# A change to a kernel

A Trainium2 kernel in raw Bass. Each change is traced through the code before it is run; then its result is given, and at the end why.

## The inputs

From the reference program:

~~~python
kernel_name = 'mk_adj_preln_d1_adj_r2_c4dc38'
_drawn_inputs = setup_inputs
def setup_inputs(seed: int=0):
    np.random.seed(seed)
    _w = jnp.asarray
    def _rec_inputs():
        import jax
        import jax.numpy as jnp
        _gk = jax.random.key(seed)
        x = 7.22e-05 + 1 * jax.random.normal(jax.random.fold_in(_gk, 1), (64, 128, 128), jnp.float32)
        _w = (1.0 + jnp.arange(128, dtype=jnp.float32)) ** (-0.5)
        _w = _w / _w.mean()
        _pij = jnp.clip(0.0625 * _w[:, None] * _w[None, :], 0.0, 1.0)
        _a = jax.random.uniform(jax.random.fold_in(_gk, 2), (64, 128, 128)) < _pij
        _af = _a.astype(jnp.float32)
        adj = _af
        _nm = jnp.ones((64, 128), dtype=bool)
        nodemask = jnp.where(_nm, 1.0, 0.0).astype(jnp.float32)
        return (x, adj, nodemask)
    x, adj, nodemask = _rec_inputs()
    def _L0_gnn_setup():
        import jax, jax.numpy as jnp
        import numpy as np
        B, N, D, C, L = (64, 256, 128, 128, 5)
        EDGE_P = 0.02
        def _gru_cell(m, h, w_ih, w_hh, b_ih, b_hh):
            gi = m @ w_ih.T + b_ih
            gh = h @ w_hh.T + b_hh
            i_r, i_z, i_n = jnp.split(gi, 3, axis=-1)
            h_r, h_z, h_n = jnp.split(gh, 3, axis=-1)
            r = jax.nn.sigmoid(i_r + h_r)
            z = jax.nn.sigmoid(i_z + h_z)
            n = jnp.tanh(i_n + r * h_n)
            return (1.0 - z) * n + z * h
        key = jax.random.key(seed)
        ks = jax.random.split(key, 8)
        x = jax.random.normal(ks[0], (B, N, D), dtype=jnp.float32)
        adj = (jax.random.uniform(ks[1], (B, N, N)) < EDGE_P).astype(jnp.float32)
        mask = jnp.ones((B, N), dtype=jnp.float32)
        s = 1.0 / np.sqrt(C).astype(np.float32)
        weight = jax.random.uniform(ks[2], (L, C, C), minval=-s, maxval=s, dtype=jnp.float32)
        w_ih = jax.random.uniform(ks[3], (3 * C, C), minval=-s, maxval=s, dtype=jnp.float32)
        w_hh = jax.random.uniform(ks[4], (3 * C, C), minval=-s, maxval=s, dtype=jnp.float32)
        b_ih = jax.random.uniform(ks[5], (3 * C,), minval=-s, maxval=s, dtype=jnp.float32)
        b_hh = jax.random.uniform(ks[6], (3 * C,), minval=-s, maxval=s, dtype=jnp.float32)
        return dict(x=x, adj=adj, mask=mask, weight=weight, w_ih=w_ih, w_hh=w_hh, b_ih=b_ih, b_hh=b_hh)
    _L0_gnn_all = _L0_gnn_setup()
    _L0_gnn_in = {k: v for k, v in _L0_gnn_all.items() if k in ('weight', 'w_ih', 'w_hh', 'b_ih', 'b_hh')}
    del _L0_gnn_all
    return {'x': x, 'adj': adj, 'nodemask': nodemask, 'L0_gnn_weight': _L0_gnn_in['weight'], 'L0_gnn_w_ih': _L0_gnn_in['w_ih'], 'L0_gnn_w_hh': _L0_gnn_in['w_hh'], 'L0_gnn_b_ih': _L0_gnn_in['b_ih'], 'L0_gnn_b_hh': _L0_gnn_in['b_hh']}
def setup_inputs(seed=0):
    import zlib
    import numpy as np
    out = dict(_drawn_inputs(seed))
    spreads = {}
    factors = {}
    for name, (base, spread) in spreads.items():
        noise = np.random.default_rng([zlib.crc32(name.encode()), seed]).standard_normal(out[name].shape)
        drawn = base * np.exp(spread * noise) if base else spread * noise
        out[name] = jnp.asarray(drawn.astype(out[name].dtype))
    for name, factor in factors.items():
        out[name] = (out[name] * factor).astype(out[name].dtype)
    return out
~~~

## The kernel

This version passes the check below.

~~~python
from contextlib import ExitStack
import concourse.bass as bass
from concourse import mybir
ALU = mybir.AluOpType
ACT = mybir.ActivationFunctionType
AX = mybir.AxisListType
F32 = mybir.dt.float32
F16 = mybir.dt.float16
I32 = mybir.dt.int32
P = 128
TG = 4
TILE = TG * P
GATES = 3
CG = GATES * P
EPS = 1e-05
GROUP = 4
RING = 2 * GROUP
EXPONENT = 0x7F800000
TOP = 2.0 ** 14
def gnn_kernel(nc, x, adj, maskT, fold_lhs, w_ihT, w_hhT, bias_ih, bias_hh, ident, out):
    B = x.shape[0]
    L = fold_lhs.shape[1]
    TILES = B // TG
    LAST = L - 1
    units = [(g * GROUP + s, l) for g in range(TILES // GROUP) for l in range(L) for s in range(GROUP)]
    N = len(units)
    at = {u: K for K, u in enumerate(units)}
    inner = [sum(l < LAST for _, l in units[:K + 1]) for K in range(N)]
    outer = [sum(l == LAST for _, l in units[:K + 1]) for K in range(N)]
    x_t = x.rearrange("(t g) n d -> t n g d", g=TG)
    adj_t = adj.rearrange("(t g) i j -> t i g j", g=TG)
    out_t = out.rearrange("(t g) n d -> t n g d", g=TG)
    with ExitStack() as ctx:
        def sb(name, shape, dt=F32):
            return ctx.enter_context(nc.sbuf_tensor(name, shape, dt))
        def bank(name):
            return ctx.enter_context(nc.psum_tensor(name, [P, TILE], F32))
        def sem(name):
            return ctx.enter_context(nc.semaphore(name))
        x_all = sb("x_all", [P, TILES, TILE])
        adj_in = sb("adj_in", [P, GROUP, TILE])
        mask_sb = sb("mask_sb", [P, B])
        ident_sb = sb("ident_sb", [P, P])
        ones = sb("ones", [P, P])
        fold_in = sb("fold_in", [P, L * P])
        wih_sb = sb("wih_sb", [P, CG])
        whh_sb = sb("whh_sb", [P, CG])
        table_warm = sb("table_warm", [P, 1])
        u_hi = sb("u_hi", [P, CG], F16)
        u_lo = sb("u_lo", [P, CG], F16)
        v_hi = sb("v_hi", [P, L, CG], F16)
        v_lo = sb("v_lo", [P, L, CG], F16)
        b_ih = sb("b_ih", [P, GATES])
        b_hh = sb("b_hh", [P, GATES])
        b_sum = sb("b_sum", [P, GATES])
        b_hn = sb("b_hn", [P, 1])
        w_max = sb("w_max", [P, 3])
        w_bound = sb("w_bound", [P, 2])
        top = sb("top", [P, 1])
        power = sb("power", [P, 1], I32)
        unscale = sb("unscale", [P, 1])
        scale = sb("scale", [P, 1])
        bn = sb("bn", [P, TG, 6])
        mean_var = sb("mean_var", [P, 2, TG, 2])
        var_eps = sb("var_eps", [P, 2, TG])
        eps = sb("eps", [P, TG])
        neg_half = sb("neg_half", [P, TG])
        rstd = sb("rstd", [P, 2, TG])
        h0 = sb("h0", [P, GROUP, TILE])
        a = sb("a", [P, RING, TILE], F16)
        h = sb("h", [P, RING, TILE])
        hp = sb("hp", [P, RING, 2 * TILE], F16)
        nat = ctx.enter_context(nc.sbuf_tensor("nat", [P, RING, 2 * TG, P], F16))
        s_hi = sb("s_hi", [P, 2, TILE], F16)
        s_lo = sb("s_lo", [P, 2, TILE], F16)
        r = sb("r", [P, TILE])
        z = sb("z", [P, 2, TILE])
        rhn = sb("rhn", [P, TILE])
        n = sb("n", [P, 2, TILE])
        diff = sb("diff", [P, 2, TILE])
        zdiff = sb("zdiff", [P, 2, TILE])
        ps_r, ps_z, ps_hn, ps_in = bank("ps_r"), bank("ps_z"), bank("ps_hn"), bank("ps_in")
        ps_s, ps_t, ps_f, ps_v = bank("ps_s"), bank("ps_t"), bank("ps_f"), bank("ps_v")
        x_loaded = [sem(f"x_loaded{i}") for i in range(RING)]
        adj_loaded = [sem(f"adj_loaded{i}") for i in range(GROUP)]
        nat_loaded = [sem(f"nat_loaded{i}") for i in range(RING)]
        stored = sem("stored")
        whh_loaded, wih_loaded, fold_loaded = sem("whh_loaded"), sem("wih_loaded"), sem("fold_loaded")
        bias_loaded, mask_loaded, ident_loaded = sem("bias_loaded"), sem("mask_loaded"), sem("ident_loaded")
        consts_set, w_max_done, bound_mm, top_done = sem("consts_set"), sem("w_max_done"), sem("bound_mm"), sem("top_done")
        w_bound_done, power_done, unscale_done, scale_done = sem("w_bound_done"), sem("power_done"), sem("unscale_done"), sem("scale_done")
        bias_done, u_hi_done, u_lo_done = sem("bias_done"), sem("u_hi_done"), sem("u_lo_done")
        v_mm, v_hi_done, v_lo_done = sem("v_mm"), sem("v_hi_done"), sem("v_lo_done")
        bn_done, aggr_done, var_done, rstd_done = sem("bn_done"), sem("aggr_done"), sem("var_done"), sem("rstd_done")
        h0_done, a_done, t_mm = sem("h0_done"), sem("a_done"), sem("t_mm")
        nat_hi_init, nat_lo_init = sem("nat_hi_init"), sem("nat_lo_init")
        h_hi_init, h_lo_init = sem("h_hi_init"), sem("h_lo_init")
        s_mm, r_mm, z_mm, in_mm, f_mm = sem("s_mm"), sem("r_mm"), sem("z_mm"), sem("in_mm"), sem("f_mm")
        s_hi_done, s_lo_done = sem("s_hi_done"), sem("s_lo_done")
        r_done, z_done, n_done = sem("r_done"), sem("z_done"), sem("n_done")
        rhn_done, npre_done, h_done = sem("rhn_done"), sem("npre_done"), sem("h_done")
        diff_done, zdiff_done, out_done = sem("diff_done"), sem("zdiff_done"), sem("out_done")
        h_hi_done, h_lo_done = sem("h_hi_done"), sem("h_lo_done")
        def block_of(tile_ap, q):
            return tile_ap[:, q * P:(q + 1) * P]
        def h_hi(t):
            return hp[:, t % RING, 0:TILE]
        def h_lo(t):
            return hp[:, t % RING, TILE:2 * TILE]
        def nat_hi(t):
            return nat[:, t % RING, 0:TG].rearrange("p g c -> p (g c)")
        def nat_lo(t):
            return nat[:, t % RING, TG:2 * TG].rearrange("p g c -> p (g c)")
        def prepared_at(K):
            g, l, j = K // (L * GROUP), K // GROUP % L, K % GROUP
            i = l - 1 if g == 0 else l
            t = (g + 1) * GROUP + i
            return (t, j) if 0 <= i < GROUP and t < TILES else (None, j)
        block = ctx.enter_context(nc.Block())
        @block.sync
        def _(sp):
            def load_x(t):
                sp.dma_start(x_all[:, t].rearrange("p (g d) -> p g d", g=TG), x_t[t]).then_inc(x_loaded[t % RING], 16)
            def load_adj(t):
                if t >= GROUP:
                    sp.wait_ge(a_done, t - GROUP + 1)
                sp.dma_start(adj_in[:, t % GROUP].rearrange("p (g d) -> p g d", g=TG), adj_t[t]).then_inc(
                    adj_loaded[t % GROUP], 16)
            def transpose(K):
                t = units[K][0]
                sp.wait_ge(h_lo_done, inner[K])
                sp.dma_start_transpose(nat[:, t % RING], hp[:, t % RING]).then_inc(nat_loaded[t % RING], 16)
            def store(K):
                t = units[K][0]
                sp.wait_ge(out_done, outer[K])
                sp.dma_start(out_t[t], x_all[:, t].rearrange("p (g d) -> p g d", g=TG)).then_inc(stored, 16)
            for t in range(GROUP):
                load_x(t)
                load_adj(t)
            for t in range(GROUP, 2 * GROUP):
                load_x(t)
                load_adj(t)
            for K in range(1, N + 3):
                if K - 1 < N and units[K - 1][1] < LAST:
                    transpose(K - 1)
                if K < N:
                    t, j = prepared_at(K)
                    if t is not None and j == 3 and t + GROUP < TILES:
                        sp.wait_ge(x_loaded[(t + GROUP) % RING], 16 * ((t + GROUP) // RING))
                        load_x(t + GROUP)
                        load_adj(t + GROUP)
                if K >= 3 and units[K - 3][1] == LAST:
                    store(K - 3)
            sp.wait_ge(stored, 16 * TILES)
        @block.tensor
        def _(pe):
            def three(ps, w_hi, w_lo, m_hi, m_lo, start, stop):
                nc.tensor.matmul(ps[:], w_hi, m_hi, start=start, stop=False)
                nc.tensor.matmul(ps[:], w_hi, m_lo, start=False, stop=False)
                return nc.tensor.matmul(ps[:], w_lo, m_hi, start=False, stop=stop)
            def h_product(K, k, ps):
                t = units[K][0]
                three(ps, block_of(u_hi, k), block_of(u_lo, k), h_hi(t), h_lo(t), True, k == 2)
            def h_products(K):
                t, l = units[K]
                if l == 0:
                    pe.wait_ge(h_lo_init, t + 1)
                else:
                    pe.wait_ge(h_lo_done, inner[at[t, l - 1]])
                if K:
                    pe.wait_ge(r_done, K)
                h_product(K, 0, ps_r)
                if K:
                    pe.wait_ge(z_done, K)
                h_product(K, 1, ps_z)
                if K:
                    pe.wait_ge(rhn_done, K)
                h_product(K, 2, ps_hn)
            def s_product(K, k, ps):
                t, l = units[K]
                return three(ps, block_of(v_hi[:, l], k), block_of(v_lo[:, l], k),
                             s_hi[:, K % 2], s_lo[:, K % 2], k == 2, True)
            def aggregate(K):
                t, l = units[K]
                if l == 0:
                    pe.wait_ge(nat_lo_init, t + 1)
                    pe.wait_ge(a_done, t + 1)
                else:
                    pe.wait_ge(nat_loaded[t % RING], 16 * (t // RING * LAST + l))
                if K:
                    pe.wait_ge(s_lo_done, K)
                for q in range(TG):
                    a_q = block_of(a[:, t % RING], q)
                    nc.tensor.matmul(block_of(ps_s, q), block_of(nat_hi(t), q), a_q, start=True, stop=False)
                    last = nc.tensor.matmul(block_of(ps_s, q), block_of(nat_lo(t), q), a_q, start=False, stop=True)
                last.then_inc(s_mm, 1)
            def transpose_first(t):
                pe.wait_ge(h0_done, t + 1)
                if t:
                    pe.wait_ge(h_hi_init, t)
                for q in range(TG):
                    last = nc.tensor.transpose(block_of(ps_t, q), block_of(h0[:, t % GROUP], q), ident_sb[:])
                last.then_inc(t_mm, 1)
            def transpose_last(K):
                t = units[K][0]
                pe.wait_ge(h_done, K + 1)
                if outer[K] > 1:
                    pe.wait_ge(out_done, outer[K] - 1)
                for q in range(TG):
                    last = nc.tensor.transpose(block_of(ps_f, q), block_of(h[:, t % RING], q), ident_sb[:])
                last.then_inc(f_mm, 1)
            def fold(l):
                if l:
                    pe.wait_ge(v_lo_done, l)
                nc.tensor.matmul(ps_v[:, 0:CG], block_of(fold_in, l), wih_sb[:], start=True, stop=True).then_inc(v_mm, 1)
            def first():
                pe.wait_ge(consts_set, 3)
                pe.wait_ge(w_bound_done, 1)
                nc.tensor.matmul(ps_f[:, 0:2], ones[:], w_bound[:], start=True, stop=True).then_inc(bound_mm, 1)
                fold(0)
                pe.wait_ge(ident_loaded, 16)
                transpose_first(0)
                aggregate(0)
                pe.wait_ge(u_lo_done, 1)
            first()
            for K in range(N):
                h_products(K)
                pe.wait_ge(s_lo_done, K + 1)
                if K % GROUP == 0 and K < L * GROUP:
                    pe.wait_ge(v_lo_done, units[K][1] + 1)
                s_product(K, 0, ps_r).then_inc(r_mm, 1)
                s_product(K, 1, ps_z).then_inc(z_mm, 1)
                if K < GROUP - 1:
                    transpose_first(K + 1)
                if K >= 2 and units[K - 2][1] == LAST:
                    transpose_last(K - 2)
                if K + 1 < N:
                    aggregate(K + 1)
                if K:
                    pe.wait_ge(n_done, K)
                s_product(K, 2, ps_in).then_inc(in_mm, 1)
                if K < LAST:
                    fold(K + 1)
                t, j = prepared_at(K)
                if t is not None and j == 3:
                    transpose_first(t)
            transpose_last(N - 2)
            transpose_last(N - 1)
        @block.scalar
        def _(act):
            def natural_high(t):
                act.wait_ge(h0_done, t + 1)
                nc.scalar.activation(nat_hi(t), h0[:, t % GROUP], ACT.Relu).then_inc(nat_hi_init, 1)
            def transposed_high(t):
                act.wait_ge(t_mm, t + 1)
                nc.scalar.activation(h[:, t % RING], ps_t[:], ACT.Relu)
                nc.scalar.activation(h_hi(t), ps_t[:], ACT.Relu).then_inc(h_hi_init, 1)
            def s_high(K):
                act.wait_ge(s_mm, K + 1)
                nc.scalar.copy(s_hi[:, K % 2], ps_s[:]).then_inc(s_hi_done, 1)
            def gate_r(K):
                act.wait_ge(r_mm, K + 1)
                if K:
                    act.wait_ge(rhn_done, K)
                nc.scalar.activation(r[:], ps_r[:], ACT.Sigmoid, bias=b_sum[:, 0:1], scale=unscale[:, 0:1]).then_inc(r_done, 1)
            def gate_z(K):
                act.wait_ge(z_mm, K + 1)
                if K >= 2:
                    act.wait_ge(zdiff_done, K - 1)
                nc.scalar.activation(z[:, K % 2], ps_z[:], ACT.Sigmoid, bias=b_sum[:, 1:2], scale=unscale[:, 0:1]).then_inc(z_done, 1)
            def gate_n(K):
                act.wait_ge(npre_done, K + 1)
                if K >= 2:
                    act.wait_ge(h_done, K - 1)
                nc.scalar.activation(n[:, K % 2], ps_in[:], ACT.Tanh, bias=b_ih[:, 2:3], scale=unscale[:, 0:1]).then_inc(n_done, 1)
            def state_high(K):
                act.wait_ge(h_done, K + 1)
                t = units[K][0]
                nc.scalar.copy(h_hi(t), h[:, t % RING]).then_inc(h_hi_done, 1)
            def v_high(l):
                act.wait_ge(v_mm, l + 1)
                nc.scalar.activation(v_hi[:, l], ps_v[:, 0:CG], ACT.Copy, scale=scale[:, 0:1]).then_inc(v_hi_done, 1)
            def first():
                act.dma_start(whh_sb[:], w_hhT).then_inc(whh_loaded, 16)
                act.dma_start(wih_sb[:], w_ihT).then_inc(wih_loaded, 16)
                act.dma_start(fold_in[:].rearrange("p (l d) -> p l d", l=L), fold_lhs).then_inc(fold_loaded, 16)
                act.wait_ge(consts_set, 2)
                nc.scalar.activation(table_warm[:], eps[:, 0:1], ACT.Sigmoid)
                natural_high(0)
                transposed_high(0)
                act.wait_ge(whh_loaded, 16)
                act.wait_ge(scale_done, 1)
                nc.scalar.activation(u_hi[:], whh_sb[:], ACT.Copy, scale=scale[:, 0:1]).then_inc(u_hi_done, 1)
                v_high(0)
                s_high(0)
                natural_high(1)
                act.wait_ge(bias_done, 2)
            first()
            for K in range(N):
                gate_r(K)
                gate_z(K)
                if K < GROUP - 1:
                    transposed_high(K + 1)
                if K + 1 < N:
                    s_high(K + 1)
                if K < GROUP - 2:
                    natural_high(K + 2)
                if K < LAST:
                    v_high(K + 1)
                gate_n(K)
                t, j = prepared_at(K)
                if t is not None and j == 2:
                    natural_high(t)
                if t is not None and j == 3:
                    transposed_high(t)
                if K and units[K - 1][1] < LAST:
                    state_high(K - 1)
        @block.vector
        def _(dve):
            def moments(t):
                dve.wait_ge(x_loaded[t % RING], 16 * (t // RING + 1))
                if t:
                    dve.wait_ge(aggr_done, t)
                for q in range(TG):
                    last = nc.vector.bn_stats(bn[:, q], block_of(x_all[:, t], q))
                last.then_inc(bn_done, 1)
            def aggregate(t):
                dve.wait_ge(bn_done, t + 1)
                if t >= 2:
                    dve.wait_ge(h0_done, t - 1)
                for q in range(TG):
                    last = nc.vector.bn_aggr(mean_var[:, t % 2, q], bn[:, q])
                last.then_inc(aggr_done, 1)
            def natural_low(t):
                dve.wait_ge(nat_hi_init, t + 1)
                nc.vector.scalar_tensor_tensor(out=nat_lo(t), in0=h0[:, t % GROUP], scalar=0.0, in1=nat_hi(t),
                                               op0=ALU.max, op1=ALU.subtract).then_inc(nat_lo_init, 1)
            def transposed_low(t):
                dve.wait_ge(h_hi_init, t + 1)
                nc.vector.tensor_tensor(h_lo(t), h[:, t % RING], h_hi(t), ALU.subtract).then_inc(h_lo_init, 1)
            def s_low(K):
                dve.wait_ge(s_hi_done, K + 1)
                nc.vector.tensor_tensor(s_lo[:, K % 2], ps_s[:], s_hi[:, K % 2], ALU.subtract).then_inc(s_lo_done, 1)
            def r_times_hn(K):
                dve.wait_ge(r_done, K + 1)
                nc.vector.scalar_tensor_tensor(out=rhn[:], in0=ps_hn[:], scalar=b_hn[:, 0:1], in1=r[:],
                                               op0=ALU.add, op1=ALU.mult).then_inc(rhn_done, 1)
            def n_input(K):
                dve.wait_ge(in_mm, K + 1)
                dve.wait_ge(rhn_done, K + 1)
                nc.vector.tensor_tensor(ps_in[:], ps_in[:], rhn[:], ALU.add).then_inc(npre_done, 1)
            def new_state(K):
                t = units[K][0]
                dve.wait_ge(zdiff_done, K + 1)
                nc.vector.tensor_tensor(h[:, t % RING], n[:, K % 2], zdiff[:, K % 2], ALU.add).then_inc(h_done, 1)
            def state_low(K):
                t = units[K][0]
                dve.wait_ge(h_hi_done, inner[K])
                nc.vector.tensor_tensor(h_lo(t), h[:, t % RING], h_hi(t), ALU.subtract).then_inc(h_lo_done, 1)
            def final(K):
                t = units[K][0]
                if outer[K] == 1:
                    dve.wait_ge(mask_loaded, 16)
                dve.wait_ge(f_mm, outer[K])
                for q in range(TG):
                    x_q = block_of(x_all[:, t], q)
                    last = nc.vector.scalar_tensor_tensor(
                        out=x_q, in0=block_of(ps_f, q), scalar=mask_sb[:, t * TG + q:t * TG + q + 1],
                        in1=x_q, op0=ALU.mult, op1=ALU.add)
                last.then_inc(out_done, 1)
            def v_low(l):
                dve.wait_ge(v_hi_done, l + 1)
                nc.vector.scalar_tensor_tensor(out=v_lo[:, l], in0=ps_v[:, 0:CG], scalar=scale[:, 0:1], in1=v_hi[:, l],
                                               op0=ALU.mult, op1=ALU.subtract).then_inc(v_lo_done, 1)
            def weight_scale():
                dve.wait_ge(whh_loaded, 16)
                nc.vector.tensor_reduce(w_bound[:, 0:1], whh_sb[:], AX.X, ALU.max, apply_absolute_value=True)
                dve.wait_ge(wih_loaded, 16)
                nc.vector.tensor_reduce(w_max[:, 0:1], wih_sb[:], AX.X, ALU.max, apply_absolute_value=True)
                dve.wait_ge(fold_loaded, 16)
                nc.vector.tensor_reduce(w_max[:, 1:2], fold_in[:], AX.X, ALU.max,
                                        apply_absolute_value=True).then_inc(w_max_done, 1)
                dve.wait_ge(w_max_done, 1)
                nc.vector.tensor_tensor(w_bound[:, 1:2], w_max[:, 0:1], w_max[:, 1:2], ALU.mult).then_inc(w_bound_done, 1)
            def scale_from_bound():
                dve.wait_ge(bound_mm, 1)
                nc.vector.tensor_reduce(top[:], ps_f[:, 0:2], AX.X, ALU.max).then_inc(top_done, 1)
                dve.wait_ge(top_done, 1)
                nc.vector.tensor_scalar(power[:], top[:].bitcast(I32), EXPONENT, None, ALU.bitwise_and).then_inc(power_done, 1)
                dve.wait_ge(power_done, 1)
                nc.vector.tensor_scalar(unscale[:], power[:].bitcast(F32), 1.0 / TOP, 2.0 ** -100, ALU.mult,
                                        ALU.max).then_inc(unscale_done, 1)
                dve.wait_ge(unscale_done, 1)
                nc.vector.reciprocal(scale[:], unscale[:]).then_inc(scale_done, 1)
            def u_low():
                dve.wait_ge(u_hi_done, 1)
                nc.vector.scalar_tensor_tensor(out=u_lo[:], in0=whh_sb[:], scalar=scale[:, 0:1], in1=u_hi[:],
                                               op0=ALU.mult, op1=ALU.subtract).then_inc(u_lo_done, 1)
            def biases():
                dve.wait_ge(bias_loaded, 32)
                nc.vector.tensor_tensor(b_sum[:], b_ih[:], b_hh[:], ALU.add).then_inc(bias_done, 1)
                nc.vector.tensor_scalar(b_hn[:], b_hh[:, 2:3], scale[:, 0:1], None, ALU.mult).then_inc(bias_done, 1)
            def first():
                moments(0)
                aggregate(0)
                weight_scale()
                moments(1)
                aggregate(1)
                scale_from_bound()
                natural_low(0)
                transposed_low(0)
                u_low()
                dve.wait_ge(scale_done, 1)
                biases()
                v_low(0)
                s_low(0)
                natural_low(1)
                dve.wait_ge(bias_done, 2)
            first()
            for K in range(N + 1):
                if K < N:
                    if K < GROUP - 2:
                        moments(K + 2)
                        aggregate(K + 2)
                    r_times_hn(K)
                    if K < GROUP - 1:
                        transposed_low(K + 1)
                    n_input(K)
                    if K + 1 < N:
                        s_low(K + 1)
                    if K < LAST:
                        v_low(K + 1)
                if K:
                    new_state(K - 1)
                if K < N:
                    if K < GROUP - 2:
                        natural_low(K + 2)
                    t, j = prepared_at(K)
                    if t is not None and j == 0:
                        moments(t)
                    if t is not None and j == 1:
                        aggregate(t)
                    if t is not None and j == 3:
                        natural_low(t)
                        transposed_low(t)
                if K >= 2 and units[K - 2][1] == LAST:
                    final(K - 2)
                if K and units[K - 1][1] < LAST:
                    state_low(K - 1)
            final(N - 1)
        @block.gpsimd
        def _(pool):
            def inverse_std(t):
                pool.wait_ge(aggr_done, t + 1)
                if t >= 2:
                    pool.wait_ge(h0_done, t - 1)
                nc.gpsimd.tensor_tensor(var_eps[:, t % 2], mean_var[:, t % 2, :, 1], eps[:], ALU.add).then_inc(var_done, 1)
                pool.wait_ge(var_done, t + 1)
                nc.gpsimd.tensor_tensor(rstd[:, t % 2], var_eps[:, t % 2], neg_half[:], ALU.pow).then_inc(rstd_done, 1)
            def layernorm(t):
                pool.wait_ge(rstd_done, t + 1)
                if t >= GROUP:
                    pool.wait_ge(nat_lo_init, t - GROUP + 1)
                    pool.wait_ge(t_mm, t - GROUP + 1)
                for q in range(TG):
                    last = nc.gpsimd.tensor_scalar(block_of(h0[:, t % GROUP], q), block_of(x_all[:, t], q),
                                                   mean_var[:, t % 2, q, 0:1], rstd[:, t % 2, q:q + 1],
                                                   ALU.subtract, ALU.mult)
                last.then_inc(h0_done, 1)
            def adjacency(t):
                pool.wait_ge(adj_loaded[t % GROUP], 16 * (t // GROUP + 1))
                if t >= RING:
                    pool.wait_ge(s_mm, at[t - RING, LAST] + 1)
                nc.gpsimd.tensor_scalar(a[:, t % RING], adj_in[:, t % GROUP], 0.0, 0.0, ALU.is_equal, ALU.is_equal).then_inc(a_done, 1)
            def change(K):
                t = units[K][0]
                pool.wait_ge(n_done, K + 1)
                if K >= 2:
                    pool.wait_ge(h_done, K - 1)
                nc.gpsimd.tensor_tensor(diff[:, K % 2], h[:, t % RING], n[:, K % 2], ALU.subtract).then_inc(diff_done, 1)
                pool.wait_ge(diff_done, K + 1)
                nc.gpsimd.tensor_tensor(zdiff[:, K % 2], z[:, K % 2], diff[:, K % 2], ALU.mult).then_inc(zdiff_done, 1)
            def first():
                nc.gpsimd.memset(eps[:], EPS).then_inc(consts_set, 1)
                nc.gpsimd.memset(neg_half[:], -0.5).then_inc(consts_set, 1)
                nc.gpsimd.memset(ones[:], 1.0).then_inc(consts_set, 1)
                pool.dma_start(ident_sb[:], ident).then_inc(ident_loaded, 16)
                pool.dma_start(b_ih[:], bias_ih).then_inc(bias_loaded, 16)
                pool.dma_start(b_hh[:], bias_hh).then_inc(bias_loaded, 16)
                pool.dma_start(mask_sb[:], maskT).then_inc(mask_loaded, 16)
                pool.wait_ge(consts_set, 2)
                for t in range(GROUP):
                    inverse_std(t)
                    layernorm(t)
                    adjacency(t)
            first()
            for K in range(N):
                change(K)
                t, j = prepared_at(K)
                if t is not None and j == 1:
                    inverse_std(t)
                    layernorm(t)
                if t is not None and j == 2:
                    adjacency(t)
def kernel(x, adj, nodemask, L0_gnn_weight, L0_gnn_w_ih, L0_gnn_w_hh, L0_gnn_b_ih, L0_gnn_b_hh):
    import numpy as np
    import concourse.bacc as bacc
    from concourse.bass_utils import run_bass_kernel_spmd
    nc = bacc.Bacc("TRN2", target_bir_lowering=False, num_devices=1)
    laid_out = {
        "x": np.asarray(x),
        "adj": np.asarray(adj),
        "maskT": np.asarray(nodemask).T,
        "fold_lhs": np.asarray(L0_gnn_weight).transpose(2, 0, 1),
        "w_ihT": np.asarray(L0_gnn_w_ih).T,
        "w_hhT": np.asarray(L0_gnn_w_hh).T,
        "bias_ih": np.asarray(L0_gnn_b_ih).reshape(GATES, P).T,
        "bias_hh": np.asarray(L0_gnn_b_hh).reshape(GATES, P).T,
        "ident": np.eye(P, dtype=np.float32),
    }
    arrays, args = {}, []
    for name, a in laid_out.items():
        a = np.ascontiguousarray(a)
        arrays[f"in_{name}"] = a
        args.append(nc.dram_tensor(f"in_{name}", a.shape, mybir.dt.from_np(a.dtype), kind="ExternalInput").ap())
    out = nc.dram_tensor("out_0", np.asarray(x).shape, F32, kind="ExternalOutput").ap()
    gnn_kernel(nc, *args, out)
    r = run_bass_kernel_spmd(nc, [arrays], core_ids=[0])
    return r.results[0]["out_0"]
~~~

## The check

Each version is built for the chip and then run in the instruction-level simulator with its race detector on. The run must end, and the outputs must be finite and agree with the reference within bounds. A version can fail by a data race, a semaphore race, a deadlock, NaN or inf, wrong values, a read of memory that it has not written, or a refusal by the build. The simulator fills memory that was never written with NaN and refuses most reads of bytes that still belong to an earlier tile.

## Change 1, to the kernel above

~~~diff
--- before.py
+++ after.py
@@ -41,6 +41,7 @@
         adj_in = sb("adj_in", [P, GROUP, TILE])
         mask_sb = sb("mask_sb", [P, B])
         ident_sb = sb("ident_sb", [P, P])
+        ident_16 = sb("ident_16", [P, P], F16)
         ones = sb("ones", [P, P])
         fold_in = sb("fold_in", [P, L * P])
         wih_sb = sb("wih_sb", [P, CG])
@@ -80,10 +81,10 @@
         diff = sb("diff", [P, 2, TILE])
         zdiff = sb("zdiff", [P, 2, TILE])
         ps_r, ps_z, ps_hn, ps_in = bank("ps_r"), bank("ps_z"), bank("ps_hn"), bank("ps_in")
-        ps_s, ps_t, ps_f, ps_v = bank("ps_s"), bank("ps_t"), bank("ps_f"), bank("ps_v")
+        ps_s, ps_t, ps_f = bank("ps_s"), bank("ps_t"), bank("ps_f")
+        ps_n = ctx.enter_context(nc.psum_tensor("ps_n", [P, 2 * TILE], F16))
         x_loaded = [sem(f"x_loaded{i}") for i in range(RING)]
         adj_loaded = [sem(f"adj_loaded{i}") for i in range(GROUP)]
-        nat_loaded = [sem(f"nat_loaded{i}") for i in range(RING)]
         stored = sem("stored")
         whh_loaded, wih_loaded, fold_loaded = sem("whh_loaded"), sem("wih_loaded"), sem("fold_loaded")
         bias_loaded, mask_loaded, ident_loaded = sem("bias_loaded"), sem("mask_loaded"), sem("ident_loaded")
@@ -101,6 +102,8 @@
         rhn_done, npre_done, h_done = sem("rhn_done"), sem("npre_done"), sem("h_done")
         diff_done, zdiff_done, out_done = sem("diff_done"), sem("zdiff_done"), sem("out_done")
         h_hi_done, h_lo_done = sem("h_hi_done"), sem("h_lo_done")
+        ident_16_done, n_mm = sem("ident_16_done"), sem("n_mm")
+        nat_hi_done, nat_lo_done = sem("nat_hi_done"), sem("nat_lo_done")
         def block_of(tile_ap, q):
             return tile_ap[:, q * P:(q + 1) * P]
         def h_hi(t):
@@ -126,10 +129,6 @@
                     sp.wait_ge(a_done, t - GROUP + 1)
                 sp.dma_start(adj_in[:, t % GROUP].rearrange("p (g d) -> p g d", g=TG), adj_t[t]).then_inc(
                     adj_loaded[t % GROUP], 16)
-            def transpose(K):
-                t = units[K][0]
-                sp.wait_ge(h_lo_done, inner[K])
-                sp.dma_start_transpose(nat[:, t % RING], hp[:, t % RING]).then_inc(nat_loaded[t % RING], 16)
             def store(K):
                 t = units[K][0]
                 sp.wait_ge(out_done, outer[K])
@@ -141,8 +140,6 @@
                 load_x(t)
                 load_adj(t)
             for K in range(1, N + 3):
-                if K - 1 < N and units[K - 1][1] < LAST:
-                    transpose(K - 1)
                 if K < N:
                     t, j = prepared_at(K)
                     if t is not None and j == 3 and t + GROUP < TILES:
@@ -186,7 +183,8 @@
                     pe.wait_ge(nat_lo_init, t + 1)
                     pe.wait_ge(a_done, t + 1)
                 else:
-                    pe.wait_ge(nat_loaded[t % RING], 16 * (t // RING * LAST + l))
+                    pe.wait_ge(nat_lo_done, inner[at[t, l - 1]])
+                    pe.wait_ge(nat_hi_done, inner[at[t, l - 1]])
                 if K:
                     pe.wait_ge(s_lo_done, K)
                 for q in range(TG):
@@ -209,14 +207,25 @@
                 for q in range(TG):
                     last = nc.tensor.transpose(block_of(ps_f, q), block_of(h[:, t % RING], q), ident_sb[:])
                 last.then_inc(f_mm, 1)
+            def transpose_inner(K):
+                t = units[K][0]
+                pe.wait_ge(h_lo_done, inner[K])
+                if inner[K] == 1:
+                    pe.wait_ge(ident_16_done, 1)
+                else:
+                    pe.wait_ge(nat_hi_done, inner[K] - 1)
+                    pe.wait_ge(nat_lo_done, inner[K] - 1)
+                for q in range(2 * TG):
+                    last = nc.tensor.transpose(block_of(ps_n, q), block_of(hp[:, t % RING], q), ident_16[:])
+                last.then_inc(n_mm, 1)
             def fold(l):
                 if l:
                     pe.wait_ge(v_lo_done, l)
-                nc.tensor.matmul(ps_v[:, 0:CG], block_of(fold_in, l), wih_sb[:], start=True, stop=True).then_inc(v_mm, 1)
+                nc.tensor.matmul(ps_f[:, 0:CG], block_of(fold_in, l), wih_sb[:], start=True, stop=True).then_inc(v_mm, 1)
             def first():
                 pe.wait_ge(consts_set, 3)
                 pe.wait_ge(w_bound_done, 1)
-                nc.tensor.matmul(ps_f[:, 0:2], ones[:], w_bound[:], start=True, stop=True).then_inc(bound_mm, 1)
+                nc.tensor.matmul(ps_in[:, 0:2], ones[:], w_bound[:], start=True, stop=True).then_inc(bound_mm, 1)
                 fold(0)
                 pe.wait_ge(ident_loaded, 16)
                 transpose_first(0)
@@ -234,6 +243,8 @@
                     transpose_first(K + 1)
                 if K >= 2 and units[K - 2][1] == LAST:
                     transpose_last(K - 2)
+                if K >= 2 and units[K - 2][1] < LAST:
+                    transpose_inner(K - 2)
                 if K + 1 < N:
                     aggregate(K + 1)
                 if K:
@@ -277,9 +288,13 @@
                 act.wait_ge(h_done, K + 1)
                 t = units[K][0]
                 nc.scalar.copy(h_hi(t), h[:, t % RING]).then_inc(h_hi_done, 1)
+            def state_natural_high(K):
+                t = units[K][0]
+                act.wait_ge(n_mm, inner[K])
+                nc.scalar.copy(nat_hi(t), ps_n[:, 0:TILE]).then_inc(nat_hi_done, 1)
             def v_high(l):
                 act.wait_ge(v_mm, l + 1)
-                nc.scalar.activation(v_hi[:, l], ps_v[:, 0:CG], ACT.Copy, scale=scale[:, 0:1]).then_inc(v_hi_done, 1)
+                nc.scalar.activation(v_hi[:, l], ps_f[:, 0:CG], ACT.Copy, scale=scale[:, 0:1]).then_inc(v_hi_done, 1)
             def first():
                 act.dma_start(whh_sb[:], w_hhT).then_inc(whh_loaded, 16)
                 act.dma_start(wih_sb[:], w_ihT).then_inc(wih_loaded, 16)
@@ -293,6 +308,8 @@
                 nc.scalar.activation(u_hi[:], whh_sb[:], ACT.Copy, scale=scale[:, 0:1]).then_inc(u_hi_done, 1)
                 v_high(0)
                 s_high(0)
+                act.wait_ge(ident_loaded, 16)
+                nc.scalar.copy(ident_16[:], ident_sb[:]).then_inc(ident_16_done, 1)
                 natural_high(1)
                 act.wait_ge(bias_done, 2)
             first()
@@ -301,6 +318,8 @@
                 gate_z(K)
                 if K < GROUP - 1:
                     transposed_high(K + 1)
+                if K >= 2 and units[K - 2][1] < LAST:
+                    state_natural_high(K - 2)
                 if K + 1 < N:
                     s_high(K + 1)
                 if K < GROUP - 2:
@@ -357,6 +376,10 @@
                 t = units[K][0]
                 dve.wait_ge(h_hi_done, inner[K])
                 nc.vector.tensor_tensor(h_lo(t), h[:, t % RING], h_hi(t), ALU.subtract).then_inc(h_lo_done, 1)
+            def state_natural_low(K):
+                t = units[K][0]
+                dve.wait_ge(n_mm, inner[K])
+                nc.vector.tensor_copy(nat_lo(t), ps_n[:, TILE:2 * TILE]).then_inc(nat_lo_done, 1)
             def final(K):
                 t = units[K][0]
                 if outer[K] == 1:
@@ -370,7 +393,7 @@
                 last.then_inc(out_done, 1)
             def v_low(l):
                 dve.wait_ge(v_hi_done, l + 1)
-                nc.vector.scalar_tensor_tensor(out=v_lo[:, l], in0=ps_v[:, 0:CG], scalar=scale[:, 0:1], in1=v_hi[:, l],
+                nc.vector.scalar_tensor_tensor(out=v_lo[:, l], in0=ps_f[:, 0:CG], scalar=scale[:, 0:1], in1=v_hi[:, l],
                                                op0=ALU.mult, op1=ALU.subtract).then_inc(v_lo_done, 1)
             def weight_scale():
                 dve.wait_ge(whh_loaded, 16)
@@ -384,7 +407,7 @@
                 nc.vector.tensor_tensor(w_bound[:, 1:2], w_max[:, 0:1], w_max[:, 1:2], ALU.mult).then_inc(w_bound_done, 1)
             def scale_from_bound():
                 dve.wait_ge(bound_mm, 1)
-                nc.vector.tensor_reduce(top[:], ps_f[:, 0:2], AX.X, ALU.max).then_inc(top_done, 1)
+                nc.vector.tensor_reduce(top[:], ps_in[:, 0:2], AX.X, ALU.max).then_inc(top_done, 1)
                 dve.wait_ge(top_done, 1)
                 nc.vector.tensor_scalar(power[:], top[:].bitcast(I32), EXPONENT, None, ALU.bitwise_and).then_inc(power_done, 1)
                 dve.wait_ge(power_done, 1)
@@ -425,6 +448,8 @@
                     r_times_hn(K)
                     if K < GROUP - 1:
                         transposed_low(K + 1)
+                    if K >= 2 and units[K - 2][1] < LAST:
+                        state_natural_low(K - 2)
                     n_input(K)
                     if K + 1 < N:
                         s_low(K + 1)
~~~

### Trace

1. The diff in order.
 - SBUF gains `ident_16` [128,128] F16.
 - Bank `ps_v` goes; `ps_n` [128, 1024] F16 arrives.
 - The `nat_loaded` semaphores go; `ident_16_done`, `n_mm`, `nat_hi_done`, `nat_lo_done` arrive.
 - SP loses `transpose(K)` with its `h_lo_done` wait.
 - PE `aggregate` for l>0 now waits on `nat_lo_done` and `nat_hi_done`.
 - PE gains `transpose_inner(K - 2)`; `fold` moves to `ps_f`; the bound matmul moves to `ps_in`.
 - ACT gains `state_natural_high` and the `ident_16` copy; `v_high` reads `ps_f`.
 - DVE gains `state_natural_low`; `v_low` reads `ps_f`; `top` reads `ps_in`.

2. Sizes. B=64, TILES=16, L=5, LAST=4, N=80, K = 20g+4l+s. `ps_n` is 1024 × 2 bytes = 2048 bytes per partition, exactly one bank. Banks: r, z, hn, in, s, t, f, n = 8, which fits. `ident_16` adds 256 bytes per partition. Semaphores fall by four net.

3. Operands of the new transposes: F16 block, F16 identity, F16 output, so the dtype is uncast as the Trainium skill's PSUM page asks. Each block is 128 halves starting at a multiple of 256 bytes, so every pair fills an aligned word. Nothing accumulates in `ps_n`, so cleared written-bits do no harm. ACT and DVE may read 2-byte PSUM. Legal.

4. Layout. The removed DMA gave nat[n, q, d] = hp[d, 128q+n]. `transpose_inner` puts block q's transpose in columns 128q; the copies take 0:512 into `nat_hi` (q 0..3) and 512:1024 into `nat_lo` (q 4..7). The values match.

5. Does every aggregate have its producer? `aggregate(K+1)` with l>0 needs unit K-3. `transpose_inner(K-3)` is issued in PE trip K-1. First case: `aggregate(4)` in trip 3 waits for inner[0]=1, and `transpose_inner(0)` is in trip 2. Last inner unit: K=75, transposed in trip 77. In trip 79, K-2=77 has l=4 and is skipped. Counts agree.

6. Could the new waits close a cycle? PE trip 2 waits for `h_lo_done` ≥ 1, made by `state_low(0)` at the end of DVE trip 1. That needs `new_state(0)`, `state_high(0)` at the end of ACT trip 1, and `natural_low(3)`, whose high half is in ACT trip 1. These depend on PE trips 0 and 1 only, `fold(2)` included. For middle K=30, unit 28 has l=2: `state_low(28)` is in DVE trip 29, again fed by PE trip 29 at latest. ACT waits for `n_mm` before `s_high(K+1)`, and DVE before `n_input(K)`; PE issues the transpose before `aggregate(K+1)` and `s_product(K,2)`. The order is the same on all three, so no cycle.

7. Is `ps_n` overwritten early? For inner[K]>1, PE waits for both copies to reach inner-1. The first write has no earlier reader. `ident_16` is written by ACT after `ident_loaded` ≥ 16, and PE waits for `ident_16_done`. Closed.

8. Is `hp` overwritten while PE reads it? `state_high(K+4)` and `state_low(K+4)` come after their engines have waited for `n_mm` at inner[K], in program order. `nat` reuse: `aggregate` of the same unit precedes the transpose on PE, and matmuls complete in program order, so `n_mm` covers it; ACT also waited on that unit's `s_mm`. Closed.

9. `ps_f` sharing. Folds run for l=0..4 in `first()` and trips 0..3, each after `v_lo_done`, which follows the ACT read. `transpose_last(16)` comes in trip 18, after PE waited for `v_lo_done` ≥ 5 in trip 16. Closed.

10. `ps_in` for the bound. DVE reads `ps_in[:, 0:2]`; the next PE write is `s_product(0, 2)`. PE waited for `u_lo_done` ≥ 1, which comes after `top_done` on DVE. Closed.

11. SP without transposes may run ahead. `load_x(8)` follows `load_adj(7)`, which waits for `a_done` ≥ 4, hence moments(0..3) are past their waits. `load_x(12)` follows `load_adj(11)`, waiting for `a_done` ≥ 8, past moments(4..7). No wait on `x_loaded` is met by a wrong increment.

12. Two readers of `ps_n`. ACT: `act.wait_ge(n_mm, inner[K])` then `nc.scalar.copy(nat_hi(t), ps_n[:, 0:TILE])`. DVE: `dve.wait_ge(n_mm, inner[K])` then `nc.vector.tensor_copy(nat_lo(t), ps_n[:, TILE:2 * TILE])`. Does anything order the two? Neither waits on `nat_hi_done` or `nat_lo_done`; only PE does. Ahead of them ACT has `gate_z(K)` and DVE has `r_times_hn(K)`, neither of which orders the copies. In trip 2 both engines tend to be parked on `n_mm` ≥ 1 and are released by the same increment.

13. Are the halves in different banks? Columns 0:512 are bytes 0..1023 and 512:1024 are bytes 1024..2047 of the same 2 KiB bank, over all four quadrants. The Trainium skill's PSUM page says two engines in one bank × quadrant at once raise a collision, ScalarE read with VectorE read included, at disjoint columns too, with readers mostly getting wrong data. Elsewhere in the code the shared banks are ordered: `s_low` waits for `s_hi_done`, `v_low` for `v_hi_done`, `gate_n` for `npre_done`. `ps_n` is the only bank that two engines reach with no edge between them.

14. Weighing. Deadlock, counts, layout, reuse and legality all close. The unordered ACT and DVE reads of one bank stand, from trip 2 onward on nearly any schedule. The bytes are disjoint and both accesses are reads, so a detector that compares only overlapping bytes would let it through; one that tracks banks would report a conflict. The forecast is a PSUM bank conflict on `ps_n`, with a pass as the alternative.

Verdict before the run: it fails with a data race (chance of passing: 42 in 100).

### Result

The version failed with a data race.

~~~text
PsumBankConflict: PSUM bank conflict (core 0): DVE READ(ps_n) and the earlier Activation READ(ps_n) both use PSUM bank 7, partitions 0-31, and nothing orders them: the earlier instruction is Activation instruction #34 and engine DVE is only synchronized with Activation instructions through #33.
Prior Instruction I-3913 : ACT TensorCopy wait:S[n_mm]>=1 out=[dt.float16@nat_set:[[8192, 128], [1, 512]]] in=[dt.float16@ps_n_set:[[1024, 128], [1, 512]]]  update:S[nat_hi_done]++1
Current Instruction I-5195 : DVE TensorCopy wait:S[n_mm]>=1 out=[dt.float16@nat_set+512:[[8192, 128], [1, 512]]] in=[dt.float16@ps_n_set+512:[[1024, 128], [1, 512]]]  update:S[nat_lo_done]++1
~~~

## Trying a fix

Steps 12 and 13 found this fault: the ACT copy into `nat_hi` and the DVE copy into `nat_lo` both carry `n_mm` >= 1 and read `ps_n`, bank 7. A repair can order them; a `nat_hi_done` wait in `state_natural_low` follows `s_low`'s pattern.

~~~diff
--- before.py
+++ after.py
@@ -380,4 +380,5 @@
                 t = units[K][0]
                 dve.wait_ge(n_mm, inner[K])
+                dve.wait_ge(nat_hi_done, inner[K])
                 nc.vector.tensor_copy(nat_lo(t), ps_n[:, TILE:2 * TILE]).then_inc(nat_lo_done, 1)
             def final(K):
~~~

The DVE read now follows the ACT read of the same unit, and PE already waits for both before refilling `ps_n`, so every bank 7 pair is ordered. ACT reaches its copy with no need of anything DVE issues after the new wait, so no cycle is expected. The next `nat_hi_done` increment follows `nat_lo_done`, hence the wait. The remaining risk is a second fault hidden behind this stop, which seems small. Chance of passing: 90 in 100.

The patched version passed the check.

The run confirms that the single wait clears the report and that no deadlock or second fault stops the kernel; the patched version was not run on a chip. The patch cures the fault: the DVE read of `ps_n` now begins after the ACT read has completed. It gives up the overlap of the two copies and keeps everything the change added.

## Why change 1 failed

The rule, from the Trainium skill's PSUM page, is that two engines may not use one PSUM bank and quadrant unordered, even when both only read and their columns are disjoint. Before the change no bank was involved: the DMA transpose carried `hp` to `nat` within SBUF. On a chip, overlapping reads of this kind raised `PSUM_COLLISION` with mostly wrong data by that page's measurement (this kernel: not run).

The trace in hindsight. Steps 12 and 13 decided it, and they hold. Step 9 has one slip: not each fold comes after `v_lo_done`, since `if l:` lets `fold(0)` skip that wait, which is harmless because `ps_f` has no earlier use. Step 12 leaves out the nearest neighbours in trip 2: `transposed_high(3)` and `transposed_low(3)` stand directly ahead of the copies, and their `h_hi_init` edge orders DVE behind ACT only up to the instruction before ACT's copy. Its words that both engines "tend to be parked" are a guess about timing that the verdict does not need, since missing order is enough. The result settles step 14's doubt: the detector tracks banks, not only overlapping bytes, and counts read against read. The patched version, with one edge between the readers, passed, which fits step 14's finding that the other matters close.

To carry over. When a change splits the evacuation of one PSUM bank between ScalarE and VectorE, look for an order between the two readers wherever they touch the same quadrant, either one semaphore or a chain of waits through another engine. A shared wait on the producer orders neither against the other. Disjoint columns of the bank do not help, while different quadrants or different banks do.
